# A change to a kernel

A Trainium2 kernel in raw Bass. Each change is traced through the code before it is run; then its result is given, and at the end why.

## The inputs

The reference program's inputs, by name, type and shape:

~~~text
x: float32 [1354, 128]
adj: float32 [1354, 1354]
L0_gnn_W: float32 [128, 128]
L0_gnn_B: float32 [128]
L0_ffn_Wg: float32 [128, 8]
L0_ffn_bg: float32 [8]
L0_ffn_bias: float32 [8]
L0_ffn_W1: float32 [8, 128, 256]
L0_ffn_b1: float32 [8, 256]
L0_ffn_W2: float32 [8, 256, 128]
L0_ffn_b2: float32 [8, 128]
L1_gnn_gat_W: float32 [3, 128, 128]
L1_gnn_gat_a: float32 [3, 256, 1]
L1_gnn_edge_Wih: float32 [384, 128]
L1_gnn_edge_Whh: float32 [384, 128]
L1_gnn_edge_bih: float32 [384]
L1_gnn_edge_bhh: float32 [384]
L1_gnn_node_Wih: float32 [384, 128]
L1_gnn_node_Whh: float32 [384, 128]
L1_gnn_node_bih: float32 [384]
L1_gnn_node_bhh: float32 [384]
L1_ffn_router_w: float32 [8, 128]
L1_ffn_w1: float32 [8, 341, 128]
L1_ffn_w2: float32 [8, 128, 341]
L1_ffn_w3: float32 [8, 341, 128]
~~~

## The kernel

This version passes the check below. Parts that the changes do not touch are left out, as marked.

~~~python
from contextlib import ExitStack
import concourse.bass as bass
from concourse import mybir
F32 = mybir.dt.float32
F32R = mybir.dt.float32r
BF16 = mybir.dt.bfloat16
I32 = mybir.dt.int32
ALU = mybir.AluOpType
ACT = mybir.ActivationFunctionType
AX = mybir.AxisListType
P = 128
N = 1354
T = -(-N // P)
NP = T * P
CW = 512
C = -(-N // CW)
E = 8
H0 = 256
M0 = H0 // P
# ... lines 20 to 38 left out
BUCKETS = 40
BELOW = 832.0
ABOVE = 16.0
ROUND = 12582912.0
HUGE = 1.0e38
NO_EDGE = -9.0e15
def rows(t):
    return min(P, N - t * P)
def width(c):
    return min(CW, N - c * CW)
def cols(c):
    return slice(c * CW, c * CW + width(c))
def tiles(c):
    return range(c * CW // P, min(T, (c + 1) * CW // P))
TILES0 = C * E * M0
LAG0 = 3
RING0 = 6
TILES1 = C * M1
LAG1 = 4
RINGM = 4
RING1 = 5
W2_PARTS = [(0, 4, P), (4, 7, P), (7, 8, HT[7][1]), (8, 12, P), (12, 15, P), (15, 16, HT[15][1]), (16, 20, P), (20, 21, P),
            (21, 22, HT[21][1])]
STAGE = 2 * H1
UNITS_C = -(-T // 2)
UNITS = C * UNITS_C
RINGY = 7
RINGT = 2
def unit(g):
    c, u = divmod(g, UNITS_C)
    return c, 2 * u, min(2, T - 2 * u)
PE0 = {
    1: [("turn", 0), ("v",)], 3: [("unit", 6)], 4: [("unit", 7)], 6: [("unit", 8)], 7: [("unit", 9)], 11: [("unit", 10), ("unit", 11)],
    12: [("mean", 1, 1)], 13: [("var", 1, 1)], 15: [("logits", 1)], 17: [("turn", 1)], 18: [("unit", 12)], 19: [("mean", 2, 0)],
    20: [("var", 2, 0), ("unit", 13)], 22: [("unit", 14)], 23: [("unit", 15)], 24: [("unit", 16), ("unit", 17)], 26: [("mean", 1, 2)],
    28: [("var", 1, 2)], 30: [("logits", 2)], 32: [("htok", 0)], 33: [("turn", 2), ("hw", 0)], 34: [("hw", 1)], 35: [("hw", 2)], 36: [("hw", 3)],
    37: [("mean", 2, 1)], 38: [("var", 2, 1)], 41: [("htok", 1)], 42: [("hw", 4)], 43: [("hw", 5)], 45: [("hw", 6)], 46: [("hw", 7)]}
# ... lines 76 to 89 stand in the diff
    8: [("sign", 12), ("mult", 12)], 9: [("cut", 11), ("step", 12)], 10: [("sign", 13), ("mult", 13)],
    11: [("x1", 1), ("center", 1, 1), ("step", 13)], 13: [("scale", 1, 1)], 15: [("rank", 1), ("sign", 14), ("turn", 1)],
    16: [("cut", 12), ("mult", 14)], 17: [("cut", 13), ("x2", 0)], 18: [("step", 14), ("sign", 15)],
    19: [("center", 2, 0), ("mult", 15), ("step", 15), ("sign", 16)], 20: [("mult", 16), ("cut", 14), ("step", 16)],
    21: [("cut", 15), ("sign", 17), ("mult", 17)], 22: [("scale", 2, 0), ("step", 17), ("cut", 16)], 23: [("diag", 0), ("cut", 17)],
    25: [("x1", 2), ("center", 1, 2), ("diag", 1)], 26: [("diag", 2)], 27: [("diag", 3), ("diag", 4), ("diag", 5)], 28: [("scale", 1, 2)],
    29: [("diag", 6), ("diag", 7)], 30: [("rank", 2), ("diag", 8), ("turn", 2)], 31: [("diag", 9), ("diag", 10)], 32: [("mask", 0)],
    33: [("x2", 1), ("mask", 1)], 34: [("mask", 2)], 35: [("mask", 3)], 36: [("mask", 4)], 37: [("center", 2, 1)], 38: [("scale", 2, 1)],
    39: [("mask", 5)], 40: [("split", 0), ("mask", 6), ("mask", 7)], 42: [("mask", 8)], 43: [("mask", 9)], 46: [("split", 1)], 47: [("mask", 10)]}
LN_ORDER = [(1, 0)]
LN_ORDER += [x[1:] for q in range(C * E * M0) for x in PE0.get(q, []) if x[0] == "mean"]
LN_ORDER += [(2, C - 1)] + [(3, c) for c in range(C)]
LN_AT = {key: n for n, key in enumerate(LN_ORDER)}
MAIN_PE = {
    (0, 0): [("spread", 3)], (0, 1): [("spread", 4)], (0, 2): [("spread", 5)], (0, 3): [("turned", 1)], (0, 4): [("spread", 6), ("gates", 0, 1)],
    (0, 5): [("spread", 7)], (0, 6): [("spread", 8)], (0, 7): [("turned", 2)], (0, 9): [("mid", 0, 1)], (1, 7): [("gates", 0, 2)],
    (1, 10): [("mid", 0, 2)], (2, 1): [("turned", 3)], (2, 9): [("turned", 4)], (2, 10): [("turned", 5), ("gates", 1, 0)], (3, 3): [("mid", 1, 0)],
    (3, 10): [("turned", 6)], (4, 0): [("turned", 7)], (4, 4): [("turned", 8), ("mean", 3, 0)], (4, 7): [("var", 3, 0)], (4, 10): [("logits", 3)],
    (6, 4): [("gates", 1, 1)], (6, 6): [("turn", 3), ("mid", 1, 1)], (7, 4): [("mean", 3, 1)], (7, 8): [("var", 3, 1)], (8, 5): [("logits", 4)]}
MAIN_DVE = {
    (0, 0): [("blend", 0, 0)], (0, 4): [("add", 0, 0)], (1, 0): [("mid", 0, 1)], (1, 4): [("blend", 0, 1)], (1, 6): [("add", 0, 1)],
# ... lines 111 to 118 stand in the diff
    ("turned", 2), ("gates", 0, 2), ("factor", 1), ("part", 1, 0), ("part", 1, 1), ("part", 1, 2), ("turned", 3), ("new", 0, 2), ("turned", 4),
# ... lines 120 to 132 stand in the diff
def build(nc, xT_d, adjT_d, W_d, B_d, Wg_d, bg_d, bias_d, W1_d, b1_d, W2_d, b2_d,
          gW_d, gWT_d, ga_d, eWih_d, eWhh_d, ebih_d, ebhh_d, nWih_d, nWhh_d, nbih_d, nbhh_d,
          rw_d, w1_d, w3_d, w2_d, out_d, rows_d):
    with ExitStack() as ctx:
        def sb(name, shape, dt=F32):
            return ctx.enter_context(nc.sbuf_tensor(name, shape, dt))
        def sem(name):
            return ctx.enter_context(nc.semaphore(name))
        def place(slot, bytes_, variants):
            out = []
            for variant in variants:
                used = 0
                with ExitStack() as inner:
                    for name, shape, dt in variant:
                        tensor = inner.enter_context(nc.sbuf_tensor(name, shape, dt))
                        if not name.startswith("pad"):
                            out.append(tensor)
                        n = 2 if dt == BF16 else 4
                        for d in shape[1:]:
                            n *= d
                        used += n
                assert used <= bytes_, (slot, used, bytes_)
            sb(slot, [P, bytes_ // 4])
            return out
        xT = sb("xT", [P, N])
        zT = sb("zT", [P, NP])
        gruw = sb("gruw", [P, 2, 3 * P])
        (regL, regLr) = place("slotL", 6 * CW * 4, [
            [("regL", [P, 6 * CW], F32)],
            [("regLr", [P, 6 * CW], F32R)],
        ])
        regR = sb("regR", [P, 1030])
        ident = sb("ident", [P, P])
        sel6 = sb("sel6", [P, 6])
        sel16f = sb("sel16f", [P, E])
        sel16 = sb("sel16", [P, E], F32R)
        tri = sb("tri", [P, E, E])
# ... lines 170 to 181 left out
        b1c = sb("b1c", [P, E * M0])
# ... lines 183 to 201 left out
        (y_units, msg, zhi, zlo, masks, wc, s_sum, w13hi, w13lo) = place("slotB", 16 * HIDDEN, [
            [("y_units", [P, RINGY, 2, CW], F32), ("msg", [P, T, P], F32), ("zhi", [P, 2, CW], F32R), ("zlo", [P, 2, CW], F32R)],
# ... lines 204 to 206 left out
        (W1hi, W1lo, W2s, hr_ring, GT0, Wl0, Wg, wcat, gWT, b2x, b2hi, b2lo, nsT, ge, pr_ring, stage, z3hi, z3lo, prr_ring) = place("slotC", 46144, [
            [("W1hi", [P, E, H0], F32R), ("W1lo", [P, E, H0], F32R), ("W2s", [P, E, M0, P], F32),
# ... lines 209 to 211 left out
            [("nsT", [P, N], F32), ("ge", [P, 4, CW], F32), ("pr_ring", [P, 7, CW], F32), ("stage", [P, 2, STAGE], F32),
             ("z3hi", [P, N], F32R), ("z3lo", [P, N], F32R)],
# ... lines 214 to 242 left out
        rank = regR[:, 0:2 * 4 * E * E].rearrange("p (i n) -> p i n", i=2)
# ... lines 244 to 316 left out
        def ln_buffers(l, c):
            w = width(c)
            n = LN_AT[l, c]
# ... lines 320 to 323 left out
        def unit_adj(g):
            c, a, k = unit(g)
            return adjT[0:rows(a), a:a + k, cols(c)]
# ... lines 327 to 332 left out
        names = """x_in adjT_in0 adjT_in1 adjT_in2 adjT_first0 adjT_first1 adjT_first2 wts0_in gate_in W1_in ffn0_in gat_in gru_in node_in
            w13_in0 w13_in1 rw_in out_done const_raw const_set zpad_set pad_zero sel16_set wc0_ps wc0_set center_ps square_set rows_ps rows_act rows_dve
            w2_in0 w2_in1
            ln_mean ln_xc ln_sq ln_var ln_log ln_y0 ln_y2 ln_step ln_z z_hi z_split
# ... lines 337 to 340 left out
            gate_ps h_ps h_relu h_gated y_mm v_ps v_set htok_ps htok_set hw_ps hw_set u18_set
# ... lines 342 to 346 left out
            w13_hi w13_lo w2_hi w2_split h1_ps h3_ps s_silu s_gated m_set m_hi m_lo y1_mm rows_out gate_in4""".split()
        s = {n: sem(n) for n in names}
        def at(eng, name, value):
            if value > 0:
                eng.wait_ge(s[name], value)
# ... lines 352 to 360 left out
        def _(sp):
            def adjT_load(c):
                full = (T - 1) * P
                sp.dma_start(adjT[:, 0:T - 1, cols(c)],
                             adjT_d[0:full, cols(c)].rearrange("(t p) n -> p t n", p=P)).then_inc(s[f"adjT_in{c}"], 16)
                sp.dma_start(adjT[0:N - full, T - 1, cols(c)], adjT_d[full:N, cols(c)]).then_inc(s[f"adjT_in{c}"], 16)
            def adjT_first():
                for i in range(3):
                    sp.dma_start(adjT[:, 2 * i:2 * i + 2, cols(0)],
                                 adjT_d[2 * i * P:2 * (i + 1) * P, cols(0)].rearrange("(t p) n -> p t n", p=P)
                                 ).then_inc(s[f"adjT_first{i}"], 16)
                full = (T - 1) * P
                sp.dma_start(adjT[:, 6:T - 1, cols(0)],
                             adjT_d[6 * P:full, cols(0)].rearrange("(t p) n -> p t n", p=P)).then_inc(s["adjT_in0"], 16)
                sp.dma_start(adjT[0:N - full, T - 1, cols(0)], adjT_d[full:N, cols(0)]).then_inc(s["adjT_in0"], 16)
# ... lines 376 to 415 left out
            def gate_rows(c):
                w = width(c)
                sp.wait_ge(s["gt_set"], C + c + 1)
                sp.dma_start(rows_d[c * E:(c + 1) * E, 0:w], GT1[0:E, cols(c)]).then_inc(s["rows_out"], 16)
# ... lines 420 to 431 left out
            def store(c):
                sp.wait_ge(s["x4_ready"], c + 1)
                sp.dma_start(out_d[:, cols(c)], xT[:, cols(c)]).then_inc(s["out_done"], 16)
# ... lines 435 to 446 left out
        def _(pool):
# ... lines 448 to 455 left out
            pool.memset(zT[:, N:NP], 0.0).then_inc(s["zpad_set"], 1)
# ... lines 457 to 461 left out
            pool.tensor_scalar(cmat[:, :], ident[:, :], 1.0 / P, None, ALU.subtract).then_inc(s["zpad_set"], 1)
# ... lines 463 to 477 left out
            pool.tensor_tensor(bucket_col[:, 0:1], bucket_col[:, 1:2], bucket_col[:, 0:1], ALU.subtract).then_inc(s["bins_set"], 1)
# ... lines 479 to 491 left out
            for e in range(E):
# ... lines 493 to 495 left out
                pool.tensor_tensor(flat(w13lo)[:, w13_part(e)], stage[:, e % 2, :], flat(w13hi)[:, w13_part(e)].bitcast(F32),
                                   ALU.subtract).then_inc(s["w13_lo"], 1)
            pool.wait_ge(s["r_set"], K * T)
            done = 0
            for i, (a, b, r) in enumerate(W2_PARTS):
# ... lines 501 to 504 left out
                for m in range(a, b):
                    ins = pool.tensor_tensor(w2_lo(m)[0:r, :], stage_w2(i)[:, m - a, :], w2_hi(m)[0:r, :].bitcast(F32), ALU.subtract)
                ins.then_inc(s["w2_split"], 1)
            pool.wait_ge(s["pv_mm"], C * K * T)
            for q in range(TILES1):
# ... lines 510 to 512 left out
                pool.tensor_tensor(mlo_buf(q)[0:r, 0:w], m1_buf(q)[0:r, 0:w], mhi_buf(q)[0:r, 0:w].bitcast(F32),
                                   ALU.subtract).then_inc(s["m_lo"], 1)
        CONSTS = 2 + 2 + PARTS + 2
        @block.scalar
        def _(act):
            def ln_square(l, c):
                n = LN_AT[l, c]
                xc, y, _ = ln_buffers(l, c)
                at(act, "ln_xc", n + 1)
                at(act, "ln_z", n - 1)
                nc.scalar.activation(y, xc, ACT.Square).then_inc(s["ln_sq"], 1)
            def ln_rsqrt(l, c):
                n, w = LN_AT[l, c], width(c)
# ... lines 526 to 529 left out
                nc.scalar.activation(y, v, ACT.Exp, scale=-0.5).then_inc(s["ln_y0"], 1)
# ... lines 531 to 545 left out
            def rec_first(g):
                act.wait_ge(s["rec_log"], g + 1)
                nc.scalar.activation(unit_y(g), unit_y(g), ACT.Exp, scale=-0.5).then_inc(s["rec_set"], 1)
# ... lines 549 to 551 left out
            def sensitivity(g):
                at(act, "sens_arg", g + 1)
                nc.scalar.activation(unit_y(g), unit_y(g), ACT.Exp, scale=-2.0).then_inc(s["sens_exp"], 1)
# ... lines 555 to 565 left out
            def negative_part(t):
# ... lines 567 to 569 left out
                nc.scalar.activation(junk[0:r, t % 2, :], adjT[0:r, t, :], ACT.Relu, scale=-1.0,
# ... lines 571 to 575 left out
            def side(task):
                kind = task[0]
                if kind == "sq":
                    rec_square(task[1])
                elif kind == "ln":
                    rec_log(task[1])
                elif kind == "inv":
                    rec_first(task[1])
                elif kind == "arg":
                    argument(task[1])
                elif kind == "exp":
                    sensitivity(task[1])
                elif kind == "center":
                    ln_square(*task[1:])
                elif kind == "var":
                    ln_rsqrt(*task[1:])
                elif kind == "rank":
                    router_exp(task[1])
                elif kind == "table":
                    act.preload_act_table_set("exp_and_others" if task[1:] else "natural_log_exp_and_others")
                elif kind == "neg":
                    negative_part(task[1])
                elif kind == "htok":
                    h_tokens(task[1])
                elif kind == "hw":
                    head_products(task[1])
            def square_first(c):
                act.wait_ge(s["center_ps"], c + 1)
                nc.scalar.activation(squares[:, cols(c)], B_CENTER[c][:, 0:width(c)], ACT.Square).then_inc(s["square_set"], 1)
# ... lines 605 to 607 left out
            def rows_y0():
                act.wait_ge(s["rows_act"], 1)
                nc.scalar.activation(rstd[:, 1, :], rstd[:, 0, :], ACT.Exp, scale=-0.5).then_inc(s["rows_act"], 1)
# ... lines 611 to 671 left out
            for q in range(TILES0):
                c, e, m = q // (E * M0), q // M0 % E, q % M0
                w = width(c)
                at(act, "h_ps", q + 1)
                at(act, "y_mm", q - RING0 + 1)
                nc.scalar.activation(hr_ring[:, q % RING0, 0:w], B_H[q % 3][:, 0:w], ACT.Relu,
                                     bias=b1c[:, e * M0 + m:e * M0 + m + 1]).then_inc(s["h_relu"], 1)
                for task in ACT0.get(q, []):
                    side(task)
            side(("center", 2, C - 1))
            side(("var", 2, C - 1))
            side(("htok", C - 1))
            for t in tiles(C - 1):
                side(("hw", t))
            act.preload_act_table_set("exp_and_others")
            at(act, "nr_set", 1)
            nc.scalar.activation(regR[:, 712:745], bq[:, 2, :], ACT.Exp, scale=-1.0).then_inc(s["g_set"], 1)
            for c in range(C):
                at(act, "ns_mm", c + 1)
                nc.scalar.copy(nsT[:, cols(c)], B_NS[c][:, 0:width(c)]).then_inc(s["ns_set"], 1)
            def gates(n, c):
# ... lines 693 to 698 left out
                nc.scalar.activation(tr[:, 0:w], b_r[:, 0:w], ACT.Tanh, scale=0.5, bias=gru_c[:, n, 0:1]).then_inc(s["gru_t"], 1)
                nc.scalar.activation(tz[:, 0:w], b_z[:, 0:w], ACT.Tanh, scale=0.5, bias=gru_c[:, n, 1:2]).then_inc(s["gru_t"], 1)
# ... lines 701 to 705 left out
            def gat_side(task):
                if task[0] == "gates":
                    gates(*task[1:])
# ... lines 709 to 722 left out
            def bucket_factor(c):
# ... lines 724 to 726 left out
                nc.scalar.activation(d, d, ACT.Exp, scale=BUCKET, bias=above[:, 0:1]).then_inc(s["x_exp"], 1)
            def spread_copy(i):
# ... lines 729 to 735 left out
                nc.scalar.activation(spread[:, k, cols(c)], bank, ACT.Relu, scale=-1.0, bias=one[0:PARTS * BUCKETS, 0:1]).then_inc(s["spread_set"], 1)
# ... lines 737 to 773 left out
            with act.If(general == 0):
                for i in range(C):
                    spread_copy(i)
                gates(0, 0)
# ... lines 778 to 785 left out
            with act.If(general == 1):
                for c in range(C):
                    gates(0, c)
                    new(0, c)
                for c in range(C):
# ... lines 791 to 794 left out
                    if c < 2:
                        support(c)
                        for task in [("table", "tanh"), ("gates", 1, c), ("new", 1, c)]:
                            gat_side(task)
                        for task in [("center", 3, c), ("table",), ("var", 3, c), ("rank", C + c)]:
# ... lines 800 to 802 left out
        def _(pe):
# ... lines 804 to 812 left out
            def ln_mean(l, c):
                n, w = LN_AT[l, c], width(c)
                at(pe, ["", "x1_ready", "x2_ready", "x3_ready"][l], c + 1)
                take_side("ln_xc", n + 1)
                nc.tensor.matmul(ln_bank(l, c)[:, 0:w], meanw[:, 0:1].to_broadcast([P, P]), xT[:, cols(c)],
                                 start=True, stop=True).then_inc(s["ln_mean"], 1)
            def ln_var(l, c):
                n, w = LN_AT[l, c], width(c)
                take_side("ln_z", n + 1)
# ... lines 822 to 838 left out
            def logits(n):
                l, c = divmod(n, C)
                at(pe, "ln_z", LN_AT[2 * l + 1, c] + 1)
                take_side("logits_read", n + 1)
                for i, t in enumerate(tiles(c)):
                    o = B_SIDE[:, i * E:(i + 1) * E]
                    mm = nc.tensor.matmul(o, zT[:, t * P:(t + 1) * P], (Wg, rw)[l][:, :], start=True, stop=True)
                mm.then_inc(s["logits_ps"], 1)
            def turn(n):
# ... lines 848 to 853 left out
            def h_tokens(c):
                at(pe, "ln_z", LN_AT[2, c] + 1)
                take_side("htok_set", c + 1)
                for i, t in enumerate(tiles(c)):
                    mm = nc.tensor.transpose(B_SIDE[:, i * P:(i + 1) * P], zT[:, t * P:(t + 1) * P], ident[:, :])
# ... lines 859 to 865 left out
            def head_products(t):
                take_side("hw_set", 2 * (t + 1))
                nc.tensor.matmul(B_SIDE[:, 0:K * P + 6], zT[:, t * P:(t + 1) * P], wcat[:, :],
                                 start=True, stop=True).then_inc(s["hw_ps"], 1)
            def side(task):
                kind = task[0]
                if kind == "unit":
                    sums(task[1])
                elif kind == "mean":
                    ln_mean(*task[1:])
                elif kind == "var":
                    ln_var(*task[1:])
                elif kind == "logits":
                    logits(task[1])
                elif kind == "turn":
                    turn(task[1])
                elif kind == "htok":
                    h_tokens(task[1])
                elif kind == "hw":
                    head_products(task[1])
                elif kind == "v":
# ... lines 887 to 890 left out
            for c in range(C):
                nc.tensor.matmul(B_CENTER[c][:, 0:width(c)], cmat[:, :], xT[:, cols(c)], start=True, stop=True).then_inc(s["center_ps"], 1)
# ... lines 893 to 915 left out
            side(("mean", 1, 0))
            keep(4)
            side(("var", 1, 0))
            keep(10)
            pe.wait_ge(s["ffn0_in"], 80)
            side(("logits", 0))
# ... lines 922 to 924 left out
            def down(q):
                c, e, m = q // (E * M0), q // M0 % E, q % M0
# ... lines 927 to 932 left out
                nc.tensor.matmul(B_Y0[:, 0:w], W2s[:, e, m, :], hr_ring[:, q % RING0, 0:w], start=False,
                                 stop=(e == E - 1 and m == M0 - 1)).then_inc(s["y_mm"], 1)
            def gate(q):
                c, e = q // (E * M0), q // M0 % E
                w = width(c)
                at(pe, "gt_set", c + 1)
                at(pe, "h_gated", (q // M0 - 1) * M0)
                nc.tensor.matmul(B_GATE[q // M0 % 2][:, 0:w], sel16[:, e:e + 1].to_broadcast([P, P]), GT0[:, c % 2, 0:w],
                                 start=True, stop=True).then_inc(s["gate_ps"], 1)
            for q in range(TILES0):
                c, e, m = q // (E * M0), q // M0 % E, q % M0
                w = width(c)
                if e == 0 and m == 0:
                    at(pe, "z_split", c + 1)
# ... lines 947 to 949 left out
                exact(B_H[q % 3][:, 0:w], (W1hi[:, e, m * P:(m + 1) * P], W1lo[:, e, m * P:(m + 1) * P]),
                      (zhi[:, c % 2, 0:w], zlo[:, c % 2, 0:w]), True, True).then_inc(s["h_ps"], 1)
# ... lines 952 to 961 left out
            def neighbours(j):
# ... lines 963 to 965 left out
                for c in range(C):
                    ns = nc.tensor.matmul(B_NS[c][:, 0:width(c)], hTok[0:r, j, :], adjT[0:r, j, cols(c)],
# ... lines 968 to 970 left out
            def scores(j):
# ... lines 972 to 976 left out
                for c in range(C):
                    mm = nc.tensor.matmul(B_E18[c][0:18, 0:width(c)], u18[0:r, j, 0, :], masks[0:r, j, cols(c)],
# ... lines 979 to 981 left out
            side(("mean", 2, C - 1))
            for j in range(8):
                scores(j)
            side(("var", 2, C - 1))
            neighbours(0)
            side(("htok", C - 1))
            for i, t in enumerate(tiles(C - 1)):
                side(("hw", t))
                neighbours(1 + i)
            for j in range(8, T):
                scores(j)
# ... lines 993 to 1000 left out
            with pe.If(any_negative == 1):
                for j in range(T):
                    r = rows(j)
                    at(pe, "nmask_set", j + 1)
                    for c in range(C):
                        mm = nc.tensor.matmul(B_E18[c][0:18, 0:width(c)], u18[0:r, j, 1, :], masks[0:r, j, cols(c)],
# ... lines 1007 to 1018 left out
            def new_product(n, c):
                w = width(c)
                nc.tensor.matmul(GRU_BANK[n][c][3][:, 0:w], gruw[:, 1, 2 * P:3 * P], zT[:, cols(c)], start=True, stop=True
# ... lines 1022 to 1028 left out
            def gates(n, c):
                w = width(c)
                src = ES[c][:, 0:w] if n else nsT[:, cols(c)]
# ... lines 1032 to 1042 left out
                hz = zT[:, cols(c)]
# ... lines 1044 to 1047 left out
            def mid(n, c):
# ... lines 1049 to 1051 left out
            def gat_side(task):
                if task[0] == "gates":
                    gates(*task[1:])
                elif task[0] == "mid":
                    mid(*task[1:])
# ... lines 1057 to 1060 left out
                else:
                    if task == ("logits", C):
# ... lines 1063 to 1147 left out
            def experts():
                pe.wait_ge(s["w13_lo"], E)
                for q in range(TILES1):
                    c, m = divmod(q, M1)
                    r, w = HT[m][1], width(c)
                    if m == 0:
                        at(pe, "z_split", C + c + 1)
# ... lines 1155 to 1159 left out
                    x = (z3hi[:, cols(c)], z3lo[:, cols(c)])
# ... lines 1161 to 1166 left out
                    for task in PE1.get(q, []):
# ... lines 1168 to 1171 left out
            with pe.If(general == 0):
                for i in range(C):
                    spread_onehot(i)
                gates(0, 0)
# ... lines 1176 to 1179 left out
                mid(0, 0)
# ... lines 1181 to 1190 left out
                    for task in MAIN_PE.get(divmod(p, T), []):
                        gat_side(task)
                between = side_free[0]
                experts()
            side_free[0] = entry
            with pe.If(general == 1):
                for c in range(C):
                    gates(0, c)
                    mid(0, c)
                for c in range(C):
                    for h in range(c * K, (c + 1) * K):
                        slow_top(h)
                        slow_total(h)
                        for p in range(h * T, (h + 1) * T):
                            attend(p, pr_ring[:, 5 + p % 2, :])
                    if c < 2:
                        gates(1, c)
                        mid(1, c)
                        for task in [("mean", 3, c), ("var", 3, c), ("logits", C + c), ("turn", C + c)][:4 - c]:
                            gat_side(task)
                side_free[0] = between
                experts()
        @block.vector
        def _(dve):
            def ln_center(l, c):
                n, w = LN_AT[l, c], width(c)
                at(dve, "ln_mean", n + 1)
                at(dve, "ln_z", n - 1)
                nc.vector.tensor_tensor(ln_buffers(l, c)[0], xT[:, cols(c)], ln_bank(l, c)[:, 0:w], ALU.subtract).then_inc(s["ln_xc"], 1)
            def ln_scale(l, c):
                n, w = LN_AT[l, c], width(c)
                xc, y, v = ln_buffers(l, c)
                at(dve, "ln_y0", n + 1)
                nc.vector.scalar_tensor_tensor(out=xc, in0=xc, scalar=-0.5, in1=y, op0=ALU.mult, op1=ALU.mult).then_inc(s["ln_step"], 1)
                at(dve, "ln_y2", n + 1)
                nc.vector.scalar_tensor_tensor(out=v, in0=ln_bank(l, c)[:, 0:w], scalar=1.0e-5, in1=v, op0=ALU.add,
                                               op1=ALU.mult).then_inc(s["ln_step"], 1)
# ... lines 1228 to 1242 stand in the diff
                nc.vector.scalar_tensor_tensor(out=y.bitcast(I32), in0=x.bitcast(I32), scalar=SIGN, in1=y.bitcast(I32),
                                               op0=ALU.bitwise_and, op1=ALU.bitwise_or).then_inc(s["newton_s"], 1)
            def newton_product(g):
                at(dve, "newton_s", g + 1)
                at(dve, "newton_y", g - RINGT + 1)
                nc.vector.tensor_tensor(unit_t(g), unit_adj(g), unit_y(g), ALU.mult).then_inc(s["newton_t"], 1)
            def newton_step(g):
                y = unit_y(g)
                at(dve, "newton_t", g + 1)
                nc.vector.scalar_tensor_tensor(out=y, in0=unit_t(g), scalar=2.0, in1=y, op0=ALU.subtract, op1=ALU.mult
                                               ).then_inc(s["newton_y"], 1)
            def newton(g):
                newton_sign(g)
                newton_product(g)
                newton_step(g)
            def cutoff(g):
                at(dve, "sens_exp", g + 1)
                nc.vector.scalar_tensor_tensor(out=unit_y(g), in0=unit_adj(g), scalar=1.0, in1=unit_y(g),
                                               op0=ALU.is_lt, op1=ALU.mult).then_inc(s["w_ready"], 1)
            step = [0]
            def link(ins):
                step[0] += 1
                ins.then_inc(s["route_step"], 1)
                dve.wait_ge(s["route_step"], step[0])
            def x1(c):
                at(dve, "gnn_mm", UNITS_C * (c + 1))
                nc.vector.tensor_tensor(xT[:, cols(c)], xT[:, cols(c)], B_GNN[:, 0:width(c)], ALU.add).then_inc(s["x1_ready"], 1)
            def route_views(n):
                l, c = divmod(n, C)
                k = len(tiles(c))
                L, D, X, G = (rt[:, i, 0:k * E].rearrange("p (t e) -> p t e", t=k) for i in (2, 0, 1, 3))
                return l, k, L, D, X, G, rs[:, 0, 0:k], rs[:, 1, 0:k]
            def route_scores(n):
                l, k, L, D, X, G, m1, m2 = route_views(n)
                at(dve, "logits_ps", n + 1)
                read = B_SIDE[:, 0:k * E].rearrange("p (t e) -> p t e", t=k)
# ... lines 1279 to 1286 left out
                nc.vector.tensor_tensor(D, L, m1.unsqueeze(2).to_broadcast([P, k, E]), ALU.subtract).then_inc(s["route_d"], 1)
# ... lines 1288 to 1294 left out
            def route_ranks(n):
                l, k, L, D, X, G, m1, m2 = route_views(n)
                g4 = [rank[:, i, 0:k * E * E].rearrange("p (t e f) -> p t e f", t=k, e=E) for i in range(2)]
# ... lines 1298 to 1304 left out
            def route_gates(n):
# ... lines 1306 to 1323 left out
                nc.vector.tensor_tensor(g16[:, 0:k, E:2 * E], G, g16[:, 0:k, 0:E].bitcast(F32), ALU.subtract).then_inc(s["gates_set"], 1)
# ... lines 1325 to 1329 left out
            def turned(n):
# ... lines 1331 to 1338 left out
                else:
                    nc.vector.tensor_copy(GT1[0:E, cols(c)], B_SIDE[0:E, 0:w]).then_inc(s["gt_set"], 1)
            usw = [u18[:, :, sg, :].rearrange("p t (r j) -> p t r j", r=PARTS) for sg in range(2)]
            def split_u(c):
                a, b = c * 4, c * 4 + len(tiles(c))
                at(dve, "hw_set", 2 * b)
                for part in range(PARTS):
                    src = (u if part == 0 else ur)[:, a:b, :]
                    link(nc.vector.tensor_copy(usw[0][:, a:b, part, :], src))
                    if part + 1 < PARTS:
                        link(nc.vector.tensor_tensor(ur[:, a:b, :], src, usw[0][:, a:b, part, :], ALU.subtract))
                for half in range(2):
                    nc.vector.tensor_copy(usw[1][:, a:b, :, half * K:(half + 1) * K],
                                          usw[0][:, a:b, :, (1 - half) * K:(2 - half) * K]).then_inc(s["u18_set"], 1)
            def row_diagonal(t):
                r = rows(t)
                at(dve, "dcol_set", t)
                nc.vector.tensor_tensor_reduce(rank[0:r, 0, 0:r], adjT[0:r, t, t * P:t * P + r], ident[0:r, 0:r], 1.0, 0.0,
                                               ALU.mult, ALU.add, dcol[0:r, t:t + 1]).then_inc(s["dcol_set"], 1)
            def positive(j):
                r = rows(j)
                at(dve, "neg_acc", j + 1)
                at(dve, "offdiag_set", j + 1)
                at(dve, "gnn_mm", UNITS)
                nc.vector.tensor_scalar(masks[0:r, j, :], adjT[0:r, j, :], 0.0, None, ALU.is_gt).then_inc(s["mask_set"], 1)
            def x2(c):
                at(dve, "y_mm", (c + 1) * E * M0)
                nc.vector.tensor_tensor(xT[:, cols(c)], xT[:, cols(c)], B_Y0[:, 0:width(c)], ALU.add).then_inc(s["x2_ready"], 1)
            def side(task):
                kind = task[0]
                if kind == "x2":
                    x2(task[1])
                elif kind == "sign":
                    newton_sign(task[1])
                elif kind == "mult":
                    newton_product(task[1])
                elif kind == "step":
                    newton_step(task[1])
                elif kind == "cut":
                    cutoff(task[1])
                elif kind == "x1":
# ... lines 1380 to 1385 stand in the diff
                    route(task[1])
                elif kind == "turn":
                    turned(task[1])
                elif kind == "split":
                    split_u(task[1])
                elif kind == "mask":
                    positive(task[1])
                elif kind == "diag":
                    row_diagonal(task[1])
                elif kind == "v":
                    dve.wait_ge(s["v_ps"], 1)
                    nc.vector.tensor_copy(wcat[:, 3 * P:3 * P + 6].rearrange("p (h k) -> p k h", h=2),
                                          B_SIDE[:, 0:6].rearrange("p (k h) -> p k h", h=2)).then_inc(s["v_set"], 1)
            def rows_step(i):
                if i == 0:
                    dve.wait_ge(s["rows_act"], 3)
                    nc.vector.scalar_tensor_tensor(out=rstd[:, 0, :], in0=B_ROWS[:, 0:T], scalar=1.0e-5, in1=rstd[:, 2, :], op0=ALU.add,
                                                   op1=ALU.mult).then_inc(s["rows_dve"], 1)
                else:
                    dve.wait_ge(s["rows_dve"], 1)
                    nc.vector.scalar_tensor_tensor(out=rstd[:, 0, :], in0=rstd[:, 0, :], scalar=3.0, in1=rstd[:, 1, :], op0=ALU.subtract,
                                                   op1=ALU.mult).then_inc(s["rows_dve"], 1)
            def message(c):
                dve.wait_ge(s["msg_ps"], c + 1)
                dve.wait_ge(s["rows_dve"], 2)
                for i, t in enumerate(tiles(c)):
                    r = rows(t)
                    ins = nc.vector.scalar_tensor_tensor(out=msg[0:r, t, :], in0=B_MSG[c][0:r, i * P:(i + 1) * P], scalar=rstd[0:r, 0, t:t + 1],
                                                         in1=Bb[0:r, :], op0=ALU.mult, op1=ALU.add)
                ins.then_inc(s["msg_set"], 1)
            dve.wait_ge(s["const_set"], CONSTS)
            nc.vector.tensor_copy(sel16[:, :], sel16f[:, :]).then_inc(s["sel16_set"], 1)
            newton(0)
            newton_sign(1)
            newton_product(1)
            newton_step(1)
            rows_step(0)
# ... lines 1423 to 1449 left out
            nc.vector.tensor_tensor(b2lo[:, :], b2x[:, :], b2hi[:, :].bitcast(F32), ALU.subtract).then_inc(s["b2_split"], 1)
            def weights_low(i):
                half = slice(i * E // 2, (i + 1) * E // 2)
                dve.wait_ge(s["W1_hi"], i + 1)
                nc.vector.tensor_tensor(W1lo[:, half, :], W1f[:, half, :], W1hi[:, half, :].bitcast(F32), ALU.subtract).then_inc(s["W1_lo"], 1)
# ... lines 1455 to 1468 left out
            for q in range(TILES0):
                c, e, m = q // (E * M0), q // M0 % E, q % M0
                w = width(c)
                at(dve, "gate_ps", q // M0 + 1)
                at(dve, "h_relu", q + 1)
                hr = hr_ring[:, q % RING0, 0:w]
                nc.vector.tensor_tensor(hr, hr, B_GATE[q // M0 % 2][:, 0:w], ALU.mult).then_inc(s["h_gated"], 1)
# ... lines 1476 to 1478 left out
            side(("center", 2, C - 1))
# ... lines 1480 to 1484 left out
            side(("scale", 2, C - 1))
# ... lines 1486 to 1495 left out
            for c in range(C):
                at(dve, "e18_mm", 1)
                nc.vector.tensor_copy(e18[:, cols(c)], B_E18[c][0:18, 0:width(c)]).then_inc(s["e18_set"], 1)
            at(dve, "flag_set", 1)
            any_negative = dve.value_load(flag[0:1, 0:1], min_val=0, max_val=1)
            with dve.If(any_negative == 1):
# ... lines 1502 to 1504 left out
                for c in range(C):
                    at(dve, "nmask_used", 1)
                    at(dve, "e18_set", C)
                    nc.vector.tensor_tensor(e18[:, cols(c)], e18[:, cols(c)], B_E18[c][0:18, 0:width(c)], ALU.add).then_inc(s["ne18_set"], 1)
# ... lines 1509 to 1520 left out
            link(nc.vector.tensor_scalar(bin_raw, bin_raw, ROUND, None, ALU.subtract))
            link(nc.vector.tensor_scalar(bin_no, bin_raw, 0.0, BUCKETS - 1.0, ALU.max, ALU.min))
            link(nc.vector.tensor_scalar(tmp, bin_no, BUCKET, BELOW, ALU.mult, ALU.subtract))
            link(nc.vector.tensor_tensor(rest, tmp, e_plus, ALU.subtract))
            nc.vector.tensor_scalar(rest, rest, -BUCKET / 2 - 1.0, BUCKET / 2 + 1.0, ALU.max, ALU.min).then_inc(s["nr_set"], 1)
            at(dve, "nr_set", 1)
            link(nc.vector.tensor_tensor(tmp, bin_raw, bin_no, ALU.subtract))
# ... lines 1528 to 1533 left out
            for i in range(PARTS):
                src = (g_col if i == 0 else tmp).rearrange("p t k -> p (t k)")
                link(nc.vector.tensor_copy(gpart[:, i, :], src))
                if i + 1 < PARTS:
                    link(nc.vector.tensor_tensor(bq[:, 4, :], src, gpart[:, i, :], ALU.subtract))
# ... lines 1539 to 1542 left out
            def mid(n, c):
# ... lines 1544 to 1551 left out
            def blend(n, c):
# ... lines 1553 to 1555 left out
                link(nc.vector.tensor_tensor(d, zT[:, cols(c)], a, ALU.subtract))
                link(nc.vector.scalar_tensor_tensor(out=d, in0=tz, scalar=1.0, in1=d, op0=ALU.add, op1=ALU.mult))
                link(nc.vector.scalar_tensor_tensor(out=d, in0=d, scalar=0.5, in1=a, op0=ALU.mult, op1=ALU.add))
            def add(n, c):
# ... lines 1560 to 1563 left out
                nc.vector.tensor_tensor(xT[:, cols(c)], xT[:, cols(c)], d, ALU.add).then_inc(s["x3_ready" if n else "x_edge"], 1)
            def gat_side(task):
                if task[0] == "mid":
                    mid(*task[1:])
                elif task[0] == "blend":
                    blend(*task[1:])
                elif task[0] == "scores":
                    route_scores(task[1])
                elif task[0] == "shares":
                    route_shares(task[1])
                elif task[0] == "ranks":
                    route_ranks(task[1])
                elif task[0] == "weights":
# ... lines 1577 to 1613 left out
            def bucket_top(c):
# ... lines 1615 to 1620 left out
                nc.vector.tensor_tensor(d, x, top.unsqueeze(2).to_broadcast(shape), ALU.subtract).then_inc(s["d_set"], 1)
# ... lines 1622 to 1631 left out
            def bucket_rest(c, i):
# ... lines 1633 to 1635 left out
                nc.vector.tensor_tensor(d, d, share_parts(c)[:, :, :, i, :], ALU.subtract).then_inc(s["share_rest"], 1)
            def numerator(p):
# ... lines 1638 to 1642 left out
                nc.vector.scalar_tensor_tensor(out=pr_ring[0:r, 4 + p % R_RING, 0:w], in0=adjT[0:r, j, cols(c)],
                                               scalar=g_col[0:r, j, k:k + 1], in1=B_F[p % F_RING][0:r, 0:w],
                                               op0=ALU.mult, op1=ALU.mult).then_inc(s["r_set"], 1)
            def experts():
                for q in range(TILES1):
# ... lines 1648 to 1660 left out
                    for task in DVE1.get(q, []):
                        gat_side(task)
                    if c and m == LAG1 - 1:
                        at(dve, "y1_mm", c * M1)
                        nc.vector.tensor_tensor(xT[:, cols(c - 1)], xT[:, cols(c - 1)], B_Y1[:, 0:width(c - 1)], ALU.add).then_inc(s["x4_ready"], 1)
                at(dve, "y1_mm", TILES1)
                nc.vector.tensor_tensor(xT[:, cols(C - 1)], xT[:, cols(C - 1)], B_Y1[:, 0:width(C - 1)], ALU.add).then_inc(s["x4_ready"], 1)
            start = step[0]
            with dve.If(general == 0):
# ... lines 1670 to 1680 left out
                mid(0, 0)
# ... lines 1682 to 1696 left out
            def scored(h, j):
                c, k = divmod(h, K)
                r, w = rows(j), width(c)
                adj, v, x = adjT[0:r, j, cols(c)], pr_ring[0:r, 0, 0:w], pr_ring[0:r, 1, 0:w]
# ... lines 1701 to 1706 left out
            with dve.If(general == 1):
                dve.sem_inc(s["b_free"], 1)
                for c in range(C):
                    mid(0, c)
                    blend(0, c)
                    add(0, c)
                for h in range(C * K):
# ... lines 1714 to 1716 left out
                    peak = B_RDEN[:, 0:w]
                    slow_link(nc.vector.memset(top, NO_EDGE))
                    for j in range(T):
                        r, _, _, v = scored(h, j)
                        slow_link(nc.vector.tensor_tensor(top[0:r, :], top[0:r, :], v, ALU.max))
                    dve.sem_inc(s["slow_max"], 1)
                    at(dve, "slow_turn", h + 1)
                    for a in range(0, w, P):
                        n = min(P, w - a)
                        slow_link(nc.vector.tensor_reduce(gen[0:n, :], B_MROW[0:n, a:a + P], AX.X, ALU.max))
                        slow_link(nc.vector.tensor_scalar(pr_ring[0:n, 3, a:a + n], ident[0:n, 0:n], gen[0:n, 0:1], None, ALU.mult))
                    dve.sem_inc(s["slow_diag"], 1)
                    at(dve, "slow_m", h + 1)
                    slow_link(nc.vector.memset(den, 0.0))
                    for j in range(T):
                        n = 2 * h * T + j
                        r, _, adj, v = scored(h, j)
                        slow_link(nc.vector.tensor_tensor(v, v, peak[0:r, :], ALU.subtract))
                        dve.sem_inc(s["slow_v"], 1)
                        at(dve, "slow_p", n + 1)
                        slow_link(nc.vector.tensor_tensor(den[0:r, :], den[0:r, :], v, ALU.add))
                    dve.sem_inc(s["slow_den"], 1)
                    at(dve, "slow_d", h + 1)
                    slow_link(nc.vector.tensor_scalar(m, B_MROW[:, 0:w], float(K), None, ALU.mult))
                    slow_link(nc.vector.reciprocal(m, m))
                    for j in range(T):
                        n, p = (2 * h + 1) * T + j, h * T + j
                        at(dve, "r_set", p)
                        r, _, adj, v = scored(h, j)
                        slow_link(nc.vector.tensor_tensor(v, v, peak[0:r, :], ALU.subtract))
                        dve.sem_inc(s["slow_v"], 1)
                        at(dve, "slow_p", n + 1)
                        slow_link(nc.vector.tensor_tensor(v, v, m[0:r, :], ALU.mult))
                        at(dve, "pv_mm", p - 1)
                        nc.vector.tensor_tensor(pr_ring[0:r, 5 + p % 2, 0:w], v, adj, ALU.mult).then_inc(s["r_set"], 1)
                    if k == K - 1 and c < 2:
# ... lines 1753 to 1759 stand in the diff
                                gat_side(task)
                for _ in range(between - step[0]):
                    link(nc.vector.memset(gen[:, :], 0.0))
                experts()
            step[0] = leave
def kernel(**inputs):
    import numpy as _np
    import concourse.bacc as _bacc
    from concourse import mybir as _mybir
    from concourse.bass_utils import run_bass_kernel_spmd as _run
    g = {k: _np.asarray(v) for k, v in inputs.items()}
    def cols3(b):
        return b.reshape(3, 128).transpose(1, 0)
    laid = {
        "xT": g["x"].transpose(1, 0),
        "adjT": g["adj"].transpose(1, 0),
        "W": g["L0_gnn_W"],
        "B": g["L0_gnn_B"].reshape(1, -1),
        "Wg": g["L0_ffn_Wg"],
        "bg": g["L0_ffn_bg"].reshape(1, -1),
        "bias": g["L0_ffn_bias"].reshape(1, -1),
        "W1": g["L0_ffn_W1"],
        "b1": g["L0_ffn_b1"].reshape(16, 128).transpose(1, 0),
        "W2": g["L0_ffn_W2"],
        "b2": g["L0_ffn_b2"],
        "gW": g["L1_gnn_gat_W"],
        "gWT": g["L1_gnn_gat_W"].transpose(2, 0, 1),
        "ga": g["L1_gnn_gat_a"].reshape(6, 128).transpose(1, 0),
        "eWih": g["L1_gnn_edge_Wih"].transpose(1, 0),
        "eWhh": g["L1_gnn_edge_Whh"].transpose(1, 0),
        "ebih": cols3(g["L1_gnn_edge_bih"]),
        "ebhh": cols3(g["L1_gnn_edge_bhh"]),
        "nWih": g["L1_gnn_node_Wih"].transpose(1, 0),
        "nWhh": g["L1_gnn_node_Whh"].transpose(1, 0),
        "nbih": cols3(g["L1_gnn_node_bih"]),
        "nbhh": cols3(g["L1_gnn_node_bhh"]),
# ... lines 1796 to 1802 left out
    for name, a in laid.items():
        a = _np.ascontiguousarray(a)
        arrays[f"in_{name}"] = a
        args.append(nc.dram_tensor(f"in_{name}", a.shape, _mybir.dt.from_np(a.dtype), kind="ExternalInput").ap())
    args.append(nc.dram_tensor("outT", (128, 1354), _mybir.dt.float32, kind="ExternalOutput").ap())
    args.append(nc.dram_tensor("rows", (24, 512), _mybir.dt.float32, kind="Internal").ap())
# ... lines 1809 to 1811 left out
~~~

## The check

Each version is built for the chip and then run in the instruction-level simulator with its race detector on. The run must end, and the outputs must be finite and agree with the reference within bounds. A version can fail by a data race, a semaphore race, a deadlock, NaN or inf, wrong values, a read of memory that it has not written, or a refusal by the build. The simulator fills memory that was never written with NaN and refuses most reads of bytes that still belong to an earlier tile. The race detector takes semaphore waits and drains, with what follows from them, as order. Queue order serves between TensorE's matmuls and transposes, except in the row-tile case below; on another engine it does not order a compute instruction's write after an earlier compute instruction's read, whatever the distance. It also counts as data races, when nothing orders them, two engines on one PSUM bank and 32-partition quadrant, reads included; two matmuls from different row tiles of one tiling mode into one bank and quadrant; and two Pool instructions in which different Q7 cores both read or both write the same 16 partitions, the cores being counted from each operand's start partition. A wait on an engine's compute instruction covers its earlier compute instructions. Most reads of SBUF or PSUM bytes last written under another tensor's name are refused, padding included.

## Change 1, to the kernel above

~~~diff
--- before.py
+++ after.py
@@ -76,14 +76,14 @@
 ACT0 = {
     0: [("sq", 9), ("ln", 9), ("arg", 7), ("exp", 7), ("inv", 9)], 2: [("arg", 8), ("sq", 10), ("ln", 10), ("inv", 10)], 3: [("exp", 8)],
     4: [("arg", 9), ("exp", 9)], 5: [("sq", 11), ("ln", 11), ("inv", 11)], 6: [("sq", 12), ("arg", 10), ("ln", 12), ("exp", 10), ("inv", 12)],
-    7: [("arg", 11)], 8: [("exp", 11), ("sq", 13), ("ln", 13), ("inv", 13)], 12: [("center", 1, 1)], 13: [("var", 1, 1)], 14: [("neg", 0)],
+    7: [("arg", 11)], 8: [("exp", 11), ("sq", 13), ("ln", 13), ("inv", 13)], 12: [("center", 1, 1)], 13: [("var", 1, 1)],
     15: [("rank", 1), ("sq", 14), ("ln", 14), ("inv", 14)], 16: [("sq", 15), ("ln", 15), ("inv", 15)], 17: [("arg", 12), ("exp", 12)],
     18: [("sq", 16), ("arg", 13), ("ln", 16), ("exp", 13), ("inv", 16)],
-    19: [("center", 2, 0), ("sq", 17), ("arg", 14), ("ln", 17), ("exp", 14), ("inv", 17)], 20: [("arg", 15), ("exp", 15), ("neg", 1)],
-    21: [("var", 2, 0), ("arg", 16), ("exp", 16), ("neg", 2)], 22: [("arg", 17), ("exp", 17)], 23: [("neg", 3), ("neg", 4)], 25: [("neg", 5)],
-    26: [("neg", 6)], 27: [("center", 1, 2), ("neg", 7)], 28: [("var", 1, 2), ("neg", 8)], 31: [("rank", 2), ("neg", 9)], 32: [("htok", 0)],
-    33: [("hw", 0), ("neg", 10)], 34: [("hw", 1)], 35: [("hw", 2)], 36: [("hw", 3)], 37: [("center", 2, 1)], 38: [("var", 2, 1)], 39: [("htok", 1)],
-    41: [("hw", 4)], 43: [("hw", 5)], 45: [("hw", 6)], 46: [("hw", 7)]}
+    19: [("center", 2, 0), ("sq", 17), ("arg", 14), ("ln", 17), ("exp", 14), ("inv", 17)], 20: [("arg", 15), ("exp", 15)],
+    21: [("var", 2, 0), ("arg", 16), ("exp", 16)], 22: [("arg", 17), ("exp", 17)], 23: [("neg", 0)], 24: [("neg", 1)], 25: [("neg", 2)],
+    26: [("neg", 3)], 27: [("center", 1, 2), ("neg", 4)], 28: [("var", 1, 2)], 29: [("neg", 5)], 30: [("neg", 6)], 31: [("rank", 2)],
+    32: [("htok", 0), ("neg", 7)], 33: [("hw", 0)], 34: [("hw", 1), ("neg", 8)], 35: [("hw", 2), ("neg", 9)], 36: [("hw", 3)],
+    37: [("center", 2, 1), ("neg", 10)], 38: [("var", 2, 1)], 39: [("htok", 1)], 41: [("hw", 4)], 43: [("hw", 5)], 45: [("hw", 6)], 46: [("hw", 7)]}
 DVE0 = {
     0: [("sign", 8), ("cut", 7), ("mult", 8)], 1: [("step", 8), ("sign", 9)], 2: [("v",), ("mult", 9)], 3: [("step", 9), ("cut", 8)],
     4: [("sign", 10), ("mult", 10), ("step", 10)], 5: [("cut", 9)], 6: [("sign", 11), ("mult", 11), ("step", 11)], 7: [("cut", 10)],
@@ -111,8 +111,8 @@
     (1, 7): [("top", 1)], (2, 0): [("share", 1)], (2, 1): [("rest", 1, 0)], (2, 2): [("rest", 1, 1)], (2, 4): [("mid", 0, 2)],
     (2, 6): [("blend", 0, 2)], (2, 7): [("add", 0, 2)], (2, 10): [("top", 2)], (3, 3): [("share", 2)], (3, 4): [("rest", 2, 0)],
     (3, 8): [("mid", 1, 0)], (3, 10): [("rest", 2, 1)], (4, 1): [("blend", 1, 0)], (4, 4): [("add", 1, 0)], (4, 8): [("center", 3, 0)],
-    (5, 0): [("scale", 3, 0)], (5, 7): [("scores", 3)], (6, 4): [("shares", 3), ("ranks", 3)], (6, 6): [("weights", 3)], (6, 7): [("turn", 3)],
-    (6, 9): [("mid", 1, 1)], (7, 2): [("blend", 1, 1)], (7, 4): [("add", 1, 1)], (7, 6): [("center", 3, 1)], (8, 5): [("scale", 3, 1)],
+    (5, 0): [("scale", 3, 0)], (5, 3): [("zsplit", 0)], (5, 7): [("scores", 3)], (6, 4): [("shares", 3), ("ranks", 3)], (6, 6): [("weights", 3)], (6, 7): [("turn", 3)],
+    (6, 9): [("mid", 1, 1)], (7, 2): [("blend", 1, 1)], (7, 4): [("add", 1, 1)], (7, 6): [("center", 3, 1)], (8, 5): [("scale", 3, 1)], (8, 6): [("zsplit", 1)],
     (8, 7): [("scores", 4)], (8, 10): [("shares", 4)]}
 MAIN_ACT = [
     ("spread", 3), ("spread", 4), ("spread", 5), ("turned", 1), ("spread", 6), ("spread", 7), ("gates", 0, 1), ("spread", 8), ("new", 0, 1),
@@ -120,13 +120,13 @@
     ("factor", 2), ("support", 0), ("gates", 1, 0), ("part", 2, 0), ("turned", 5), ("part", 2, 1), ("new", 1, 0), ("part", 2, 2), ("table",),
     ("turned", 6), ("turned", 7), ("turned", 8), ("center", 3, 0), ("var", 3, 0), ("rank", 3), ("support", 1), ("table", "tanh"), ("gates", 1, 1),
     ("new", 1, 1), ("center", 3, 1), ("table",), ("var", 3, 1), ("rank", 4)]
-PE1 = {0: [("gates", 1, 2)], 1: [("mid", 1, 2)], 9: [("turn", C + 1)], 12: [("mean", 3, 2)], 16: [("var", 3, 2)],
-       28: [("logits", C + 2)], 36: [("turn", C + 2)]}
+PE1 = {
+    0: [("gates", 1, 2)], 1: [("mid", 1, 2)], 9: [("turn", 4)], 12: [("mean", 3, 2)], 16: [("var", 3, 2)], 28: [("logits", 5)], 38: [("turn", 5)]}
 ACT1 = {0: [("gates", 1, 2)], 1: [("new", 1, 2)], 14: [("center", 3, 2)], 17: [("table",), ("var", 3, 2)],
         30: [("table",), ("rank", C + 2)]}
-DVE1 = {0: [("mid", 1, 2)], 1: [("blend", 1, 2)], 2: [("add", 1, 2)], 5: [("ranks", C + 1)], 7: [("weights", C + 1)],
-        9: [("turn", C + 1)], 13: [("center", 3, 2)], 18: [("scale", 3, 2)], 29: [("scores", C + 2)], 31: [("shares", C + 2)],
-        32: [("ranks", C + 2)], 34: [("weights", C + 2)], 37: [("turn", C + 2)]}
+DVE1 = {
+    0: [("mid", 1, 2)], 1: [("blend", 1, 2)], 2: [("add", 1, 2)], 5: [("ranks", 4)], 7: [("weights", 4)], 9: [("turn", 4)], 13: [("center", 3, 2)],
+    18: [("scale", 3, 2)], 20: [("zsplit", 2)], 29: [("scores", 5)], 31: [("shares", 5)], 32: [("ranks", 5)], 34: [("weights", 5)], 39: [("turn", 5)]}
 GBUF = 5
 SPLIT_AFTER = 4 * T + 5
 THREE = 6
@@ -1228,15 +1228,18 @@
                 at(dve, "ln_step", 2 * n + 2)
                 nc.vector.scalar_tensor_tensor(out=zT[:, cols(c)], in0=v, scalar=3.0, in1=xc, op0=ALU.subtract,
                                                op1=ALU.mult).then_inc(s["ln_z"], 1)
-                if l in (1, 3):
-                    hi, lo = (zhi[:, c % 2, 0:w], zlo[:, c % 2, 0:w]) if l == 1 else (z3hi[:, cols(c)], z3lo[:, cols(c)])
-                    k = c + (C if l == 3 else 0)
-                    if l == 1:
-                        at(dve, "h_ps", (c - 1) * E * M0)
-                    at(dve, "ln_z", n + 1)
-                    nc.vector.tensor_copy(hi, zT[:, cols(c)]).then_inc(s["z_hi"], 1)
-                    at(dve, "z_hi", k + 1)
-                    nc.vector.tensor_tensor(lo, zT[:, cols(c)], hi.bitcast(F32), ALU.subtract).then_inc(s["z_split"], 1)
+                if l == 1:
+                    ln_split(1, c)
+            def ln_split(l, c):
+                n, w = LN_AT[l, c], width(c)
+                hi, lo = (zhi[:, c % 2, 0:w], zlo[:, c % 2, 0:w]) if l == 1 else (z3hi[:, cols(c)], z3lo[:, cols(c)])
+                k = c + (C if l == 3 else 0)
+                if l == 1:
+                    at(dve, "h_ps", (c - 1) * E * M0)
+                at(dve, "ln_z", n + 1)
+                nc.vector.tensor_copy(hi, zT[:, cols(c)]).then_inc(s["z_hi"], 1)
+                at(dve, "z_hi", k + 1)
+                nc.vector.tensor_tensor(lo, zT[:, cols(c)], hi.bitcast(F32), ALU.subtract).then_inc(s["z_split"], 1)
             def newton_sign(g):
                 at(dve, "rec_set", g + 1)
                 x, y = unit_adj(g), unit_y(g)
@@ -1380,6 +1383,8 @@
                     x1(task[1])
                 elif kind == "center":
                     ln_center(*task[1:])
+                elif kind == "zsplit":
+                    ln_split(3, task[1])
                 elif kind == "scale":
                     ln_scale(*task[1:])
                 elif kind == "rank":
@@ -1753,7 +1758,7 @@
                         mid(1, c)
                         blend(1, c)
                         add(1, c)
-                        for task in [("center", 3, c), ("scale", 3, c), ("scores", C + c), ("shares", C + c)]:
+                        for task in [("center", 3, c), ("scale", 3, c), ("zsplit", c), ("scores", C + c), ("shares", C + c)]:
                             gat_side(task)
                         if c == 0:
                             for task in [("ranks", C), ("weights", C), ("turn", C)]:
~~~

### Trace

1. The diff, in order:
- ACT0: the `("neg", t)` tasks move from keys 14, 20, 21, 23 to 28, 31 and 33 to keys 23 to 37 (adjT, junk, `neg_acc`).
- MAIN_DVE: `("zsplit", 0)` at (5,3) and `("zsplit", 1)` at (8,6).
- PE1: `C + 1` and `C + 2` become 4 and 5, and turn 5 moves from 36 to 38.
- DVE1: the same literals, `("zsplit", 2)` at 20, and turn 5 from 37 to 39.
- `ln_scale`: the split becomes `ln_split(l, c)`, called directly only for l == 1 (zhi, zlo, z3hi, z3lo, zT, `z_hi`, `z_split`).
- DVE `side`: a branch for "zsplit".
- The general branch: `("zsplit", c)` after `("scale", 3, c)`.

2. ACT0 contents. Is any task lost or duplicated? The new neg placement is 23:0, 24:1, 25:2, 26:3, 27:4, 29:5, 30:6, 32:7, 34:8, 35:9, 37:10. That is eleven tasks for T = ceil(1354/128) = 11, in ascending order. The others (arg, exp, sq, ln, inv, center, var, rank, htok, hw) keep their keys and relative order. No dict key is repeated: 12, 13, 15, and so on up to 46. Counts on `neg_acc` keep their meaning.

3. Can the later neg tasks deadlock DVE? `positive(j)` waits `at(dve, "neg_acc", j + 1)`. DVE masks stand at 32:0, 33:1, 34:2, 35:3, 36:4, 39:5, 40:6 and 7, 42:8, 43:9, 47:10. First: neg 0 is at ACT 23, mask 0 at DVE 32. Middle: neg 5 at 29, mask 5 at 39. In the tail: neg 8 at 34, mask 8 at 42; neg 10 at 37, mask 10 at 47. ACT at trip q needs `h_ps` q+1 and `y_mm` q-5, that is, DVE gating of earlier trips. At ACT 37 this is y_mm 32, so products gated well before DVE 47. No cycle arises from these printed waits.

4. Does a neg task now meet a diag task badly? DVE diag t stands at 23, 25, 26, 27, 29, 30 and 31, and reads adjT while writing dcol and rank. neg reads adjT and writes junk. Two reads of adjT do not conflict. The waits of `negative_part` and the place of junk are in left-out lines. On the printed side, neg 10 already followed `("htok", 0)` and `("hw", 0)` in ACT's list; it now also follows hw 1 to 3, and precedes htok 1. The writer of `offdiag_set` is also left out; mask j waits for it separately. Nothing printed contradicts the move.

5. Does neg change an activation table? It is Relu between Exp and Ln tasks. The Trainium skill page on ScalarE activation LUTs puts relu in every set, so the move selects no wrong set.

6. MAIN_DVE. Do (5,3) and (8,6) duplicate keys? The printed neighbours are (5,0), (5,7), (8,5), (8,7) and (8,10), so both are new. The loop covers heads 0 to 8 and j 0 to 10, so both lie inside, with later keys after them. Dispatch: ("center", 3, 0) and ("scale", 3, 0) already travel through `gat_side` to handlers printed only in `side`; the fallback itself is left out, but the general branch's scale goes the same way. "zsplit" has its branch in `side`, with `ln_split(3, task[1])`.

7. Semaphore values of the split. l == 1 runs bring z_hi and z_split to C = 3. `k = c + C` gives 3, 4, 5 for zsplit 0, 1, 2; each does `then_inc(s["z_hi"], 1)` and then waits k+1 = 4, 5, 6. The order is (5,3), (8,6), DVE1 20, so z_hi goes 4, 5, 6 exactly. z_split becomes 4, 5, 6. PE waits `C + c + 1` = 4, 5, 6. All increments come from DVE in order, so no other increment can satisfy a wait.

8. Operands of the split: `at(dve, "ln_z", n + 1)` with n = LN_AT[3, c] covers the write of zT cols(c). `tensor_copy` writes z3hi, then `z_hi` orders the read through `hi.bitcast(F32)`. z3hi is declared [P, N] F32R and written whole over the columns before PE reads it. For c = 2 the width is 1354-1024 = 330, used consistently. zT, z3hi and z3lo are SBUF, legal for VectorE. No printed later task rewrites zT cols(c).

9. Removed waits. The old scale ended with waits on ln_z and z_hi in DVE. From (5,0) to (5,3), is something on DVE writing v or xc while the final ln step still reads them? Between those keys only the main loop's own work runs. `numerator` writes `pr_ring[.., 4 + p % R_RING]`, at most slots 4 to 6. ln center 0 is at (4,8) and scale at (5,0), so xc has to survive trips of that same ring; the passing order shows the ring is not those buffers. The gap (8,5) to (8,6) is one trip. In experts, center is at 13 and scale at 18: five trips cycle a RINGM of 4, so xc cannot lie in that ring, and 18 to 20 adds no new slot. The next `ln_center` has `at(dve, "ln_z", n - 1)`; with two buffer sets that covers the reuse. In addition, zsplit 0 precedes center 1 at (7,6), and zsplit 1 precedes center 2. The suspicion closes.

10. The third split inside experts. Could PE demand it before DVE reaches 20? W2_PARTS ends at 22, so M1 = 22 and TILES1 = 66. PE waits for z_split 6 at q = 44. DVE trip 20 needs only products near 20. For c = 0 the value 4 comes from (5,3); for c = 1, at q = 22, the value 5 comes from (8,6), before experts. No cycle.

11. Turn 5. PE 38 follows logits 5 at 28; DVE weights 5 are at 34 and turn 5 at 39. PE at 38 needs DVE work of about trip 34, DVE at 39 needs the turn issued at 38. Side bank order on PE is unchanged: mean, var, logits, turn. The gate row for c = 2 is used from q = 44, and `gate_rows(2)` waits gt_set 2C = 6, raised at 39. A SP `store(0)` depends on x4_ready at q = 25, earlier. The margin is five trips.

12. The general branch for c = 0 and 1 runs scale then zsplit, and c = 2 comes from DVE1 in `experts()`. Totals match the fast branch. `ln_split` uses no `link`, so `start`, `between` and `leave` are untouched. `ln_split` is defined after `ln_scale` but before any call.

13. Weighing: every moved item keeps its order and count. The riskiest new access is the delayed read of zT and write of z3hi and z3lo for c = 2 at DVE 20, closed by `at(dve, "ln_z", n + 1)` and by PE's wait for z_split 6 at q = 44. The remaining doubt lies in junk and the left-out neg waits. The forecast is a pass.

Verdict before the run: it passes the check (chance of passing: 88 in 100).

### Result

The version passed the check.

## Why change 1 passed

A near version deadlocked:

~~~text
DeadlockException: Deadlock detected!
simulate(): machine quiescent with 37 timeline(s) still parked — deadlock:
  core 0 I-1061: parked on SemWait { wait: SyncWait { sync_type: semaphore, id: 172, ant_name: Some("h_ps"), wait_mode: sem_ge_imm, wait_value: Some(46), wait_reg: None }, receive_overhead_ns: 4 }
  core 0 I-3004: parked on SemWait { wait: SyncWait { sync_type: semaphore, id: 174, ant_name: Some("h_gated"), wait_mode: sem_ge_imm, wait_value: Some(42), wait_reg: None }, receive_overhead_ns: 29 }
[cut]
~~~

From that version to this one:

~~~diff
--- before.py
+++ after.py
@@ -112,6 +112,6 @@
     (2, 6): [("blend", 0, 2)], (2, 7): [("add", 0, 2)], (2, 10): [("top", 2)], (3, 3): [("share", 2)], (3, 4): [("rest", 2, 0)],
     (3, 8): [("mid", 1, 0)], (3, 10): [("rest", 2, 1)], (4, 1): [("blend", 1, 0)], (4, 4): [("add", 1, 0)], (4, 8): [("center", 3, 0)],
-    (5, 0): [("scale", 3, 0)], (5, 3): [("split", 0)], (5, 7): [("scores", 3)], (6, 4): [("shares", 3), ("ranks", 3)], (6, 6): [("weights", 3)], (6, 7): [("turn", 3)],
-    (6, 9): [("mid", 1, 1)], (7, 2): [("blend", 1, 1)], (7, 4): [("add", 1, 1)], (7, 6): [("center", 3, 1)], (8, 5): [("scale", 3, 1)], (8, 6): [("split", 1)],
+    (5, 0): [("scale", 3, 0)], (5, 3): [("zsplit", 0)], (5, 7): [("scores", 3)], (6, 4): [("shares", 3), ("ranks", 3)], (6, 6): [("weights", 3)], (6, 7): [("turn", 3)],
+    (6, 9): [("mid", 1, 1)], (7, 2): [("blend", 1, 1)], (7, 4): [("add", 1, 1)], (7, 6): [("center", 3, 1)], (8, 5): [("scale", 3, 1)], (8, 6): [("zsplit", 1)],
     (8, 7): [("scores", 4)], (8, 10): [("shares", 4)]}
 MAIN_ACT = [
@@ -127,5 +127,5 @@
 DVE1 = {
     0: [("mid", 1, 2)], 1: [("blend", 1, 2)], 2: [("add", 1, 2)], 5: [("ranks", 4)], 7: [("weights", 4)], 9: [("turn", 4)], 13: [("center", 3, 2)],
-    18: [("scale", 3, 2)], 20: [("split", 2)], 29: [("scores", 5)], 31: [("shares", 5)], 32: [("ranks", 5)], 34: [("weights", 5)], 39: [("turn", 5)]}
+    18: [("scale", 3, 2)], 20: [("zsplit", 2)], 29: [("scores", 5)], 31: [("shares", 5)], 32: [("ranks", 5)], 34: [("weights", 5)], 39: [("turn", 5)]}
 GBUF = 5
 SPLIT_AFTER = 4 * T + 5
@@ -1384,5 +1384,5 @@
                 elif kind == "center":
                     ln_center(*task[1:])
-                elif kind == "split":
+                elif kind == "zsplit":
                     ln_split(3, task[1])
                 elif kind == "scale":
@@ -1759,5 +1759,5 @@
                         blend(1, c)
                         add(1, c)
-                        for task in [("center", 3, c), ("scale", 3, c), ("split", c), ("scores", C + c), ("shares", C + c)]:
+                        for task in [("center", 3, c), ("scale", 3, c), ("zsplit", c), ("scores", C + c), ("shares", C + c)]:
                             gat_side(task)
                         if c == 0:
~~~

The riskiest place is the DVE dispatcher, which already gave `"split"` a meaning: `split_u(task[1])`, reached from `("split", 0)` at DVE0 trip 40 and `("split", 1)` at 46. The new branch stands before that one in the same `elif` chain. What keeps it right is its distinct name, `elif kind == "zsplit":`, above `ln_split(3, task[1])`.

In the near version that branch read `elif kind == "split":`, so trip 40 called `ln_split(3, 0)`. LN_ORDER is (1,0), (1,1), (2,0), (1,2), (2,1), (2,2), (3,0), so `LN_AT[3, 0]` is 6 and `at(dve, "ln_z", n + 1)` waits for 7. By trip 40 only five scales have been issued. The later ones sit behind this wait on the same queue, so it cannot be met.

The message fits. DVE trips 0 to 40 raise `h_gated` to 41, and I-3004 is parked on `h_gated` 42, likely PE before the gate matmul at q = 44. I-1061 is parked on `h_ps` 46, likely ACT at q = 45 under `at(act, "h_ps", q + 1)`. The DVE wait itself is not in the excerpt. The deciding rule, first matching branch wins and an engine's own later increment cannot release it, comes from the code.

The trace in hindsight. Steps 6 to 8 carried the forecast: the branch exists, z_hi and z_split count 4, 5, 6, and `ln_z` covers the zT write. Step 6 tested the new name only for having a branch and never asked whether it clashed with `("split", 0)`, the real risk. Step 13 is false in "every moved item keeps its order": neg 7 stood at 27 before `("htok", 0)` at 32 and now follows it, and neg 10 now follows hw 1 to 3, as step 4 had said. Step 4 rested on left-out lines of `negative_part`; step 9 partly on the left-out `ln_buffers` and R_RING; step 10 inferred M1 = 22. The pass settles the doubts on junk and the neg waits for the simulator only; a chip run is not run.

To carry over. When a new task kind is added to a string dispatcher shared by several schedules, check every schedule for that name and see which branch matches first; then compare the wait it reaches with the increments issued earlier on that engine.
